# A change to a kernel

A Trainium2 kernel in Tile. Each change is traced through the code before it is run; then its result is given, and at the end why.

## The inputs

From the reference program:

~~~python
kernel_name = 'mk_decoder_preln_d1_seqx_r4_c10cc1'
~~~

The reference program's inputs, by name, type and shape:

~~~text
x: float32 [2, 512, 1024]
pos_BxS: int32 [2, 512]
ctx_1024: float32 [2, 1024, 256]
L0_attn_q_weight: float32 [1024, 1024]
L0_attn_q_scale: float32 [1024]
L0_attn_k_weight: float32 [256, 1024]
L0_attn_k_scale: float32 [256]
L0_attn_v_weight: float32 [256, 1024]
L0_attn_v_scale: float32 [256]
L0_attn_o_weight: float32 [1024, 1024]
L0_attn_o_scale: float32 [1024]
L0_xattn_attn_read_w: float32 [256, 3, 4]
L0_xattn_attn_read_g: float32 [768]
L0_xattn_attn_read_b: float32 [768]
L0_xattn_qkv_w: float32 [3, 256, 256]
L0_xattn_attn_wod_w: float32 [264, 256]
L0_xattn_attn_wab_w: float32 [112, 256]
L0_xattn_attn_wab_b: float32 [112]
L0_xattn_attn_du_w: float32 [256, 8]
L0_xattn_attn_du_b: float32 [256]
L0_xattn_mlp_read_w: float32 [256, 2, 4]
L0_xattn_mlp_read_g: float32 [512]
L0_xattn_mlp_read_b: float32 [512]
L0_xattn_mlp_wod_w: float32 [264, 1024]
L0_xattn_mlp_wab_w: float32 [112, 1024]
L0_xattn_mlp_wab_b: float32 [112]
L0_xattn_mlp_du_w: float32 [256, 8]
L0_xattn_mlp_du_b: float32 [256]
L0_ffn_gate: float32 [8, 16]
L0_ffn_kernel: float32 [1024, 1024]
L0_ffn_bias: float32 [1024]
L0_ffn_lora_A: float32 [16, 32, 1024]
L0_ffn_lora_B: float32 [16, 1024, 32]
L0_ffn_lora_A_shared: float32 [32, 1024]
L0_ffn_lora_B_shared: float32 [1024, 32]
~~~

## The kernel

This version passes the check below. Parts that the changes do not touch are left out, as marked.

~~~python
import math
from contextlib import ExitStack
import numpy as np
import concourse.bass as bass
import concourse.tile as tile
from concourse import mybir
from concourse.masks import make_identity
from concourse._compat import with_exitstack
F32 = mybir.dt.float32
BF16 = mybir.dt.bfloat16
I32 = mybir.dt.int32
AF = mybir.ActivationFunctionType
ALU = mybir.AluOpType
AX = mybir.AxisListType
P = 128
NB = 2
S = 512
NT = S // P
D = 1024
ND = D // P
H = 256
NOUT = H + 112 + 8
EPS = 1e-5
TWO_PI = 2.0 * math.pi
def _head_bits(v, bits):
    m, e = math.frexp(v)
    return math.ldexp(math.trunc(m * 2.0**bits), e - bits)
def _centred(v):
    return v - TWO_PI * round(v / TWO_PI)
def chain(*streams):
    for stream in streams:
        yield from stream
class Kernel:
    def __init__(self, ctx, tc, a, out):
        self.tc, self.nc, self.a, self.out = tc, tc.nc, a, out
        e = ctx.enter_context
        self.cp = e(tc.tile_pool(name="const", bufs=1))
        self.sb = e(tc.tile_pool(name="sb", bufs=1))
        self.ps = e(tc.tile_pool(name="ps", bufs=1, space=bass.MemoryType.PSUM))
        dram = e(tc.tile_pool(name="dram", bufs=1, space=bass.MemoryType.DRAM))
        self.kept = [[dram.tile([P, D], F32, name=f"kept{b}{q}") for q in range(NT)] for b in range(NB)]
# ... lines 42 to 45 left out
        self.deferred = []
    def together(self, *streams):
        for _ in self.merged(*streams):
            pass
# ... lines 50 to 67 left out
    def part(self, stream, time):
        while time > 0:
            piece = next(stream, None)
            if piece is None:
                return
            yield piece
            time -= piece[0] if isinstance(piece, tuple) else piece
    def lanes(self, streams, limit):
        waiting, going = list(streams), []
        while waiting or going:
            while waiting and len(going) < limit:
                going.append([waiting.pop(0), self.now])
            lane = next((g for g in going if g[1] <= self.now), None)
            if lane is None:
                yield 0.0, min(g[1] for g in going) - self.now
                continue
            piece = next(lane[0], None)
            if piece is None:
                going.remove(lane)
                continue
            t, pause = piece if isinstance(piece, tuple) else (piece, 0.0)
            lane[1] = self.now + t + pause
            yield t
    def flush(self):
        for step in self.deferred:
            step()
        self.deferred = []
    def _name(self, what):
        self.n += 1
        return f"{self.stage}_{what}_{self.n}"
    def slab(self, shape, dtype=F32):
        return self.sb.tile(shape, dtype, tag="slab", name=self._name("slab"), bufs=12)
    def probs(self, shape, dtype=F32):
        return self.sb.tile(shape, dtype, tag="probs", name=self._name("probs"), bufs=4)
    def page(self, shape):
        return self.sb.tile(shape, F32, tag="page", name=self._name("page"), bufs=8)
    def row(self, shape, dtype=F32):
        return self.sb.tile(shape, dtype, tag="row", name=self._name("row"), bufs=10)
    def small(self, shape, tag, bufs=4):
        return self.sb.tile(shape, F32, tag=tag, name=self._name(tag), bufs=bufs)
    def const(self, shape, what, dtype=F32, tag=None):
        return self.cp.tile(shape, dtype, tag=tag or what, name=what)
    def bank(self, shape, dtype=F32):
        return self.ps.tile(shape, dtype, tag="bank", name=self._name("bank"), bufs=2)
    def pair(self):
        return self.ps.tile([P, 2, 512], F32, tag="pair", name=self._name("pair"), bufs=3)
    def pin(self, instruction):
        self.tc.keep_in_program_order(instruction)
    def mm(self, *args, **kw):
        self.pin(self.nc.tensor.matmul(*args, **kw))
    def turn_block(self, dst, src, ident):
        self.pin(self.nc.tensor.transpose(dst, src, ident))
    def evacuate(self, dst, src, by=None):
        self.turn += 1
        if by == "vector" or by is None and self.turn % 2:
            self.nc.vector.tensor_copy(dst, src)
        else:
            self.nc.scalar.copy(dst, src)
    def accumulate(self, dst, pairs):
        last = len(pairs) - 1
        for i, (l, r) in enumerate(pairs):
            self.mm(dst, lhsT=l, rhs=r, start=i == 0, stop=i == last)
    def accumulating(self, dst, pairs, each, step=8):
        last = len(pairs) - 1
        for i, (l, r) in enumerate(pairs):
            self.mm(dst, lhsT=l, rhs=r, start=i == 0, stop=i == last)
            if (i + 1) % step == 0 or i == last:
                yield each * (i % step + 1)
            if i + 1 == 2 * step:
                self.flush()
    def load(self, dst, src):
        self.tc.keep_in_program_order(self.nc.sync.dma_start(out=dst, in_=src))
    def exp_and_log(self):
        self.tc.keep_in_program_order(
            self.nc.scalar.preload_act_table_set("natural_log_exp_and_others")
        )
    def constants(self):
        nc = self.nc
        self.ident = self.const([P, P], "ident")
        make_identity(nc, self.ident)
        self.ident16 = self.const([P, P], "ident16", BF16)
        nc.vector.tensor_copy(self.ident16, self.ident)
        self.ones = self.const([P, P], "ones")
        nc.gpsimd.memset(self.ones, 1.0)
        self.ones16 = self.const([P, P], "ones16", BF16)
        nc.gpsimd.memset(self.ones16, 1.0)
        self.late = []
        for i, sign in enumerate((1, -1)):
            m = self.const([P, P], f"late{i}", BF16)
            nc.gpsimd.memset(m, 0.0)
            nc.gpsimd.affine_select(
                out=m, in_=m, compare_op=ALU.is_ge, fill=-1e30,
                base=0, pattern=[[-sign, P]], channel_multiplier=sign,
            )
            self.late.append(m)
        self.parts = [self.const([P, NT, 4, 32], f"parts{i}", BF16) for i in range(2)]
        for t in self.parts:
            nc.gpsimd.memset(t, 0.0)
        self.flip = 0
        self.eps = self.const([P, 1], "eps")
        nc.gpsimd.memset(self.eps, EPS)
        self.eye = self.const([P, 32], "eye")
        nc.vector.tensor_reduce(
            self.eye, self.ident.rearrange("p (j r) -> p r j", j=4), AX.X, ALU.add
        )
    def nan_to_num(self, dst, y, then=None):
        nc = self.nc
        m = self.row(list(y.shape))
        nc.gpsimd.tensor_scalar(dst, y, 1e6, -1e6, ALU.min, ALU.max)
        nc.gpsimd.tensor_scalar(m, y, 0.0, 0.0, ALU.mult, ALU.is_equal)
        def rest():
            self.pin(nc.vector.scalar_tensor_tensor(dst, y, 0.0, dst, ALU.max, ALU.min))
            nc.vector.copy_predicated(dst, m.bitcast(I32), y)
            if then:
                then()
        self.deferred.append(rest)
    def statistics(self, parts, n=1):
        nc = self.nc
        mv = self.small([P, n, 2], f"mv{n}")
        for o in range(n):
            st = self.small([P, 2, 6], "st")
            for i, piece in enumerate(parts[o]):
                nc.vector.bn_stats(st[:, i, :], piece)
            nc.vector.bn_aggr(mv[:, o, :], st[:, : len(parts[o])])
        r = self.small([P, n], f"rstd{n}")
        nc.scalar.activation(r, mv[:, :, 1], AF.Ln, bias=self.eps)
        nc.scalar.activation(r, r, AF.Exp, scale=-0.5)
        return mv, r
    def normalised(self, x):
        mv, r = self.statistics([[x[:, :512], x[:, 512:]]])
        self.nc.vector.tensor_scalar(x, x, mv[:, 0, 0:1], r, ALU.subtract, ALU.mult)
        return mv, r
    def transposes(self, src, g):
        t = self.bank([P, 4, P])
        for i in range(4):
            c = 4 * g + i
            self.turn_block(t[:, i, :], src[:, c * P : (c + 1) * P], self.ident)
        return t
    def transposed(self, dst, src):
        for g in range(2):
            self.evacuate(dst[:, 4 * g : 4 * g + 4, :], self.transposes(src, g))
    def addends(self, d, src):
        nc = self.nc
        rest = self.row(list(src.shape))
        nc.scalar.copy(d[0], src)
        nc.vector.tensor_tensor(rest, src, d[0], ALU.subtract)
        nc.scalar.copy(d[1], rest)
        nc.gpsimd.tensor_tensor(d[2], rest, d[1], ALU.subtract)
    def scores(self, lhs, rhs, width, stop):
        s = [self.pair() for _ in range(2)]
        for j in (2, 0, 1, 3):
            self.mm(
                s[j // 2][:, j % 2, width], lhsT=lhs(j), rhs=rhs(j), start=True, stop=stop
            )
        return s
    def maxima(self, q, k, causal, done, before):
        nc = self.nc
        mx = self.small([P, NT, 4], "mx")
        for qt in range(NT):
# ... lines 227 to 248 left out
        def turned():
            yield 0.0
            t = self.bank([P, NT, P], BF16)
            for qt in range(NT):
                self.turn_block(t[:, qt, :], parts[:, qt].rearrange("p j i -> p (j i)"), self.ident16)
            shift = self.sb.tile([P, S], BF16, tag="shift", name=self._name("shift"), bufs=8)
            nc.scalar.copy(shift, t.rearrange("p a b -> p (a b)"))
            done.append(shift)
            yield 0.4
        return turned()
    def attention(self, groups, operands, scale, causal):
        nc = self.nc
        ops = {}
        def probabilities(g, kt):
            if kt == 0:
                ops[g] = operands(g)
            q, k, _, shift, _ = ops[g]
            q0 = kt * P if causal else 0
            s = self.scores(
                lambda j: k(j, kt * P, (kt + 1) * P), lambda j: q(j, q0, S), slice(q0, S), False
            )
            for j in range(4):
                if causal:
                    self.mm(
                        s[j // 2][:, j % 2, q0 : q0 + P], lhsT=self.ident16, rhs=self.late[1],
                        start=False, stop=False,
                    )
            for j in range(4):
                r = slice(32 * j, 32 * j + 3)
                self.mm(
                    s[j // 2][:, j % 2, q0:], lhsT=self.ones16[r, :], rhs=shift[r, q0:], start=False, stop=True
                )
            p = self.probs([P, 4, S])
            for pr in range(2):
                nc.scalar.activation(p[:, 2 * pr : 2 * pr + 2, q0:], s[pr][:, :, q0:], AF.Exp, scale=scale)
            return p
        width = [1 - kt / NT if causal else 1 for kt in range(NT)]
        steps = [(g, kt) for g in range(groups) for kt in range(NT)]
        later = probabilities(*steps[0])
        before = iter(())
        yield 1.6
        for n, (g, kt) in enumerate(steps):
# ... lines 291 to 294 left out
            if kt == 0:
                out = self.bank([P, S])
            q0 = kt * P if causal else 0
            v = ops[g][2]
            for j in range(4):
                self.mm(
                    out[32 * j : 32 * j + 32, q0:], lhsT=v(kt, j), rhs=p[:, j, q0:],
                    start=kt == 0, stop=kt == NT - 1,
                )
            yield 1.1 * width[kt]
            t = next(before, None)
            if not causal and kt:
                for h in (slice(0, 2), slice(2, 4)):
                    self.pin(nc.vector.tensor_tensor(p[:, h, :], held[:, h, :], p[:, h, :], ALU.add))
            held = p
            if t is not None:
                yield t[0]
            if kt == NT - 1:
                av = self.row([P, S])
                nc.scalar.copy(av, out)
                before = self.finish(ops.pop(g)[4], av, None if causal else held)
        yield from before
    def finish(self, dst, av, added):
        nc = self.nc
        yield 0.0, 5.0
        if added is None:
            sums, at = av, 16
        else:
            t = self.bank([P, S])
            for j in range(4):
                self.mm(
                    t[32 * j : 32 * j + 32, :], lhsT=self.ones[:, :32], rhs=added[:, j, :], start=True, stop=True
                )
            sums, at = self.row([P, S]), 0
            nc.scalar.copy(sums, t)
            yield 1.1, 1.0
        t = self.bank([P, S])
        for qt in range(NT):
            self.turn_block(t[:, qt * P : (qt + 1) * P], sums[:, qt * P : (qt + 1) * P], self.ident)
        inv = self.small([P, NT, 4], "inv")
        self.pin(nc.vector.reciprocal(inv, t.rearrange("p (a j i) -> p a j i", a=NT, i=32)[:, :, :, at]))
        wide = self.row([P, NT, 4, 32])
        self.pin(nc.vector.tensor_copy(wide, inv.unsqueeze(3).to_broadcast([P, NT, 4, 32])))
        yield 0.5, 1.5
        t = self.bank([P, S])
        for qt in range(NT):
            self.turn_block(
                t[:, qt * P : (qt + 1) * P], wide[:, qt].rearrange("p j i -> p (j i)"), self.ident
            )
        dst(av, t)
        yield 0.5, 0.0
    def binary_weights(self, w, dst, chunk, first, scalar):
        nc = self.nc
        col = slice(first + chunk, first + chunk + 1)
        wn = self.page([P, D])
        self.load(wn, w[chunk * P : (chunk + 1) * P, :])
        yield 0.0, 3.0
        if scalar:
            size = self.row([P, D], BF16)
            self.pin(nc.scalar.activation(size, wn, AF.Abs, accum_out=self.mean[:, col]))
        else:
            nc.vector.tensor_reduce(self.mean[:, col], wn, AX.X, ALU.add, apply_absolute_value=True)
        nc.vector.tensor_scalar(self.mean[:, col], self.mean[:, col], 1.0 / D, 1e-8, ALU.mult, ALU.max)
        inv = self.small([P, 1], "inv_mean")
        nc.vector.reciprocal(inv, self.mean[:, col])
        yield 0.0, 4.0
        sg = self.row([P, D], BF16)
        self.pin(nc.scalar.activation(sg, wn, AF.Sign, scale=inv))
        nc.vector.tensor_tensor(self.cs[:, col], self.mean[:, col], self.wscale[:, col], ALU.mult)
        yield 0.0, 3.0
        t = self.bank([P, ND, P], BF16)
        for i in range(ND):
            self.turn_block(t[:, i, :], sg[:, i * P : (i + 1) * P], self.ident16)
        self.evacuate(dst, t)
        yield 0.6, 1.0
    def scale_rows(self, dst, first, n):
        for g in range(0, n, 4):
            m = min(4, n - g)
            t = self.bank([P, 4, P])
            for i in range(m):
                dg = self.row([P, P])
                c = first + g + i
                self.nc.vector.tensor_scalar(dg, self.ident, self.cs[:, c : c + 1], None, ALU.mult)
                self.mm(t[:, i, :], lhsT=self.ones, rhs=dg, start=True, stop=True)
            self.evacuate(dst[:, g * P : (g + m) * P], t[:, :m, :].rearrange("p a b -> p (a b)"))
            yield 0.3 * m
    def split_inputs(self, b, xt):
        def tile_of(q):
            x = self.page([P, D])
            self.load(x, self.a["x"][b * S + q * P : b * S + (q + 1) * P, :])
            self.normalised(x)
            yield 0.0, 8.0
            for g in range(2):
                t = self.transposes(x, g)
                self.addends([d[:, 4 * g : 4 * g + 4, q * P : (q + 1) * P] for d in xt], t)
                yield 0.4, 2.0
        return self.lanes([tile_of(q) for q in range(NT)], NT)
    def projections(self, b, xt, w):
        nc = self.nc
        qs = [self.slab([P, 4, S]) for _ in range(2)]
        kv = self.slab([P, 2, 2, S])
        v = kv[:, 1].rearrange("p a (c d) -> p (a c) d", d=H)
        self.qkv[b] = (qs, kv, v)
        def features(dst, cols, col):
            t = self.bank([P, S])
            yield from self.accumulating(
                t, [(cols(i), xt[n][:, i, :]) for i in range(ND) for n in range(3)], 0.217
            )
            y = self.row([P, S])
            nc.scalar.activation(y, t, AF.Copy, scale=self.cs[:, col : col + 1])
            self.nan_to_num(dst, y)
# ... lines 406 to 428 left out
    def group(self, b, g):
        qs, kv, v = self.qkv[b]
        kr = self.row([P, S])
        r0 = 32 * (g % 4)
        for j in range(4):
            self.load(kr[32 * j : 32 * j + 32, :], kv[r0 : r0 + 32, 0, g // 4, :])
        return (
            lambda j, lo, hi: qs[g // 4][32 * j : 32 * j + 32, g % 4, lo:hi],
            lambda j, lo, hi: kr[32 * j : 32 * j + 32, lo:hi],
            lambda t, j: v[:, t, 32 * g : 32 * g + 32],
        )
    def maxima_1(self, b):
        self.shifts[b] = []
        later = self.group(b, 0)
        left = iter(())
        for g in range(8):
            q, k, _ = later
            if g < 7:
                later = self.group(b, g + 1)
            left = yield from self.maxima(q, k, False, self.shifts[b], left)
        yield 0.0, 4.0
        yield from left
    def attention_1(self, b):
        nc = self.nc
        at = [self.slab([P, ND, S], BF16) for _ in range(3)]
        self.at[b] = at
        later = {0: self.group(b, 0)}
        def operands(g):
            if g < 7:
                later[g + 1] = self.group(b, g + 1)
            def normalised(av, inv):
                nc.vector.tensor_tensor(av, av, inv, ALU.mult)
                self.addends([d[:, g, :] for d in at], av)
            return *later.pop(g), self.shifts[b][g], normalised
        return self.attention(8, operands, 1.0 / math.sqrt(32.0), False)
    def output_weights(self):
        self.wo = [self.slab([P, ND, 512], BF16) for _ in range(2)]
        yield from self.lanes(
            [
                self.binary_weights(self.a["o_weight"], self.wo[c // 4][:, :, (c % 4) * P : (c % 4 + 1) * P], c, 12, True)
                for c in range(8)
            ],
            2,
        )
        self.co = self.const([P, D], "co")
        yield from self.scale_rows(self.co, 12, 8)
    def output_1(self, b):
        nc = self.nc
        at = self.at[b]
        for q in range(NT):
            x = self.page([P, D])
            self.load(x, self.a["x"][b * S + q * P : b * S + (q + 1) * P, :])
            for h in range(2):
                cols = slice(h * 512, (h + 1) * 512)
                t = self.bank([P, 512])
                yield from self.accumulating(
                    t,
                    [(at[n][:, i, q * P : (q + 1) * P], self.wo[h][:, i, :]) for i in range(ND) for n in range(3)],
                    0.217,
                )
                y = self.row([P, 512])
                nc.vector.tensor_tensor(y, t, self.co[:, cols], ALU.mult)
                clean = self.row([P, 512])
                def added(x=x, cols=cols, clean=clean, q=q, last=h == 1):
                    nc.gpsimd.tensor_tensor(x[:, cols], x[:, cols], clean, ALU.add)
                    if last:
                        self.load(self.kept[b][q][:, :], x)
                self.nan_to_num(clean, y, added)
        yield 0.0, 4.0
        self.flush()
    def tokens(self, b, q):
        return self.x[b][q // 2][:, q % 2, :]
    def rotations(self):
        nc, a = self.nc, self.a
        T = NB * NT
# ... lines 504 to 506 left out
        used = 0
        def taken(*shape):
            nonlocal used
            n = math.prod(shape)
            used += n
            t = work[:, used - n : used]
            return t if len(shape) == 1 else t.rearrange("p (a b) -> p a b", b=shape[1])
        posf = taken(T)
        nc.vector.tensor_copy(posf, pos)
        inv = taken(8)
# ... lines 517 to 524 left out
        N = T * 8
        magic = 1.5 * 2.0**23
        def rounded(dst, src, scale):
            nc.vector.tensor_scalar(dst, src, scale, magic, ALU.mult, ALU.add)
            nc.vector.tensor_scalar(dst, dst, -magic, None, ALU.add)
        def add_scaled(dst, x, scale, y):
            nc.vector.scalar_tensor_tensor(dst, x, scale, y, ALU.mult, ALU.add)
        parts = taken(3, N)
        n = taken(3, N)
# ... lines 534 to 541 left out
        nc.vector.tensor_scalar(parts[:, 2, :], high, e1, None, ALU.mult)
        small = taken(N)
        nc.vector.tensor_scalar(small, low, d - d1, None, ALU.mult)
        add_scaled(small, high, e - e1, small)
        c1 = _head_bits(TWO_PI, 12)
        c2 = _head_bits(TWO_PI - c1, 12)
        c3 = TWO_PI - c1 - c2
        def reduce_turns(x, n):
            rounded(n, x, 1.0 / TWO_PI)
            for c in (c1, c2, c3):
                add_scaled(x, n, -c, x)
        reduce_turns(parts, n)
        r = parts[:, 0, :]
        for y in (parts[:, 1, :], parts[:, 2, :], small):
            nc.vector.tensor_tensor(r, r, y, ALU.add)
        reduce_turns(r, n[:, 0, :])
        top = 3.1415925
        nc.vector.tensor_scalar(r, r, top, -top, ALU.min, ALU.max)
        sc = self.const([P, 3, N], "rotations")
        q = parts[:, 1, :]
        nc.vector.scalar_tensor_tensor(q, r, -1.0, r, ALU.mult, ALU.min)
        nc.vector.tensor_scalar(q, q, 0.5 * math.pi, None, ALU.add)
        yield 0.0, 150.0
        self.pin(nc.scalar.activation(sc[:, 0, :], r, AF.Sin))
        self.pin(nc.scalar.activation(sc[:, 1, :], q, AF.Sin))
        self.exp_and_log()
        nc.vector.tensor_scalar(sc[:, 2, :], sc[:, 0, :], -1.0, None, ALU.mult)
        self.sincos = sc
    def rotation_table(self, b):
        nc = self.nc
        toks = slice(b * NT, (b + 1) * NT)
        sin, cos, neg = (self.sincos[:, i, :].rearrange("p (t f) -> p t f", f=8)[:, toks, :] for i in range(3))
        table = self.slab([P, 3, S])
        for kind, rows in enumerate(((cos, cos, neg, sin), (cos, cos, cos, cos), (neg, sin, neg, sin))):
            pat = self.row([P, NT, 4, 4, 8])
            for i, what in enumerate(rows):
                nc.gpsimd.tensor_copy(pat[:, :, :, i, :], what.unsqueeze(2).to_broadcast([P, NT, 4, 8]))
            pat = pat.rearrange("p t s i f -> p (t s i f)")
            self.evacuate(table[:, kind, :].rearrange("p (t n) -> p t n", n=P), self.transposes(pat, 0))
            yield 0.5
        self.table[b] = table
    def read(self, x, w, gb, nout, dst, q):
        nc = self.nc
        xt = self.page([P, ND, P])
        for g in range(2):
            self.evacuate(xt[:, 4 * g : 4 * g + 4, :], self.transposes(x, g))
            yield 0.5, 0.5 + g
        n = nout * 32
        yn = self.page([P, nout, 2, 4, 32])
        for h in range(2):
            t = self.bank([P, 4, nout, 32])
            for c in range(4):
                self.mm(
                    t[:, c].rearrange("p o h -> p (o h)"), lhsT=xt[:, 4 * h + c, :], rhs=w[:, 4 * h + c, :],
                    start=True, stop=True,
                )
            self.evacuate(yn[:, :, h].rearrange("p o c h -> p c o h"), t)
            yield n / 128 * 1.0, 0.5 + 5.5 * h
        rows = [yn[:, o].rearrange("p a c h -> p (a c h)") for o in range(nout)]
        mv, rstd = self.statistics([[r] for r in rows], nout)
        for o in range(nout):
            nc.vector.tensor_scalar(
                rows[o], rows[o], mv[:, o, 0:1], rstd[:, o : o + 1], ALU.subtract, ALU.mult
            )
        yield 0.0, 3.0
        yn = yn.rearrange("p o a c h -> p (o a c h)")
        for g in range(0, 2 * nout, 4):
            m = min(4, 2 * nout - g)
            t = self.bank([P, 4, P])
            for i in range(m):
                self.turn_block(t[:, i, :], yn[:, (g + i) * P : (g + i + 1) * P], self.ident)
            for i in range(m):
                c = g + i
                self.turn += 1
                o = dst(c)[:, q * P : (q + 1) * P]
                if self.turn % 2:
                    nc.vector.tensor_scalar(
                        o, t[:, i, :], gb[:, 0, c : c + 1], gb[:, 1, c : c + 1], ALU.mult, ALU.add
                    )
                else:
                    nc.scalar.activation(
                        o, t[:, i, :], AF.Identity, scale=gb[:, 0, c : c + 1], bias=gb[:, 1, c : c + 1]
                    )
            yield 0.12 * m, 0.5
    def state_weights(self):
        a = self.a
        self.wr1 = self.const([P, 8, 96], "read1", tag="read")
        self.load(self.wr1, a["read1"])
        self.gb1 = self.const([P, 2, 6], "gain1")
        self.load(self.gb1, a["gain1"])
    def state_inputs(self, b):
        nc = self.nc
        yield from self.rotation_table(b)
        ys = [self.page([P, 2, S]) for _ in range(3)]
        self.norm[b] = {}
        def tile_of(q):
            x = self.page([P, D])
            self.load(x, self.kept[b][q][:, :])
            mv, r = self.normalised(x)
            keep = self.small([P, 2], "norm", bufs=8)
            nc.vector.tensor_copy(keep[:, 1:2], r)
            nc.vector.tensor_scalar(keep[:, 0:1], mv[:, 0, 0:1], r, -1.0, ALU.mult, ALU.mult)
            self.norm[b][q] = keep
            yield 0.0, 8.0
            yield from self.read(x, self.wr1, self.gb1, 3, lambda c: ys[c // 2][:, c % 2, :], q)
        yield from self.lanes([tile_of(q) for q in range(NT)], 2)
        yield 0.0, 1.0
        table = self.table[b]
        qq = self.slab([P, 4, S])
        kk = self.slab([P, 4, S])
        v = self.slab([P, NT, 512])
        for kind, (y, dst) in enumerate(((ys[0], qq), (ys[1], kk), (ys[1], None))):
            w = self.page([P, 2, 512])
            self.load(w, self.a["proj"][:, kind])
            for g in range(4):
                t = self.bank([P, S])
                self.accumulate(t, [(w[:, i, g * P : (g + 1) * P], y[:, i, :]) for i in range(2)])
                to = self.row([P, S]) if dst is None else dst[:, g, :]
                nc.vector.tensor_tensor(to, t, table[:, kind, :], ALU.mult)
                if dst is None:
                    nc.gpsimd.tensor_tensor(kk[:, g, :], kk[:, g, :], to, ALU.add)
                yield 1.7
        w = self.page([P, 2, H])
        self.load(w, self.a["values"])
        nc.gpsimd.memset(v.rearrange("p q (h i) -> p q h i", i=32)[:, :, :, 16:], 1.0)
        for q in range(NT):
            t = self.bank([P, H])
            self.accumulate(t, [(ys[2][:, i, q * P : (q + 1) * P], w[:, i, :]) for i in range(2)])
            self.evacuate(
                v[:, q, :].rearrange("p (h i) -> p h i", i=32)[:, :, :16], t.rearrange("p (h i) -> p h i", i=16)
            )
            yield 0.9
        self.state[b] = [
            (
                lambda j, lo, hi, g=g: qq[32 * j : 32 * j + 32, g, lo:hi],
                lambda j, lo, hi, g=g: kk[32 * j : 32 * j + 32, g, lo:hi],
                lambda t, j, g=g: v[:, t, (4 * g + j) * 32 : (4 * g + j + 1) * 32],
            )
            for g in range(4)
        ]
    def maxima_2(self, b):
        self.shifts[b] = []
        left = iter(())
        for g in range(4):
            q, k, _ = self.state[b][g]
            left = yield from self.maxima(q, k, True, self.shifts[b], left)
        yield 0.0, 4.0
        yield from left
    def attention_2(self, b):
        at = self.slab([P, 4, S])
        self.at[b] = at
        def operands(g):
            return (
                *self.state[b][g],
                self.shifts[b][g],
                lambda av, inv: self.nc.vector.tensor_tensor(at[:, g, :], av, inv, ALU.mult),
            )
        return self.attention(4, operands, 0.25, True)
    def write_weights(self, n, nk):
        a = self.a
        w = [self.slab([P, 4, NOUT]) for _ in range(nk // 4)]
        for i, t in enumerate(w):
            self.load(t, a[f"write{n}"][:, 4 * i : 4 * i + 4])
        if n not in self.small_weights:
            bias = self.const([P, 112], f"bias{n}")
            self.load(bias, a[f"bias{n}"].partition_broadcast(P))
            du = self.const([9, H], f"du{n}")
            self.load(du, a[f"du{n}"])
            self.small_weights[n] = bias, du
        return w, *self.small_weights[n]
# ... lines 712 to 749 left out
    def write(self, hs, delta, spa, out, g, bskip):
# ... lines 751 to 763 left out
        nc.scalar.activation(m, m, AF.Exp, scale=-1.0)
# ... lines 765 to 783 left out
        nc.gpsimd.tensor_tensor(hs[:, :, 3], hs[:, :, 3], k, ALU.add)
    def write_1(self, b):
        nc = self.nc
        self.x[b] = [self.slab([P, 2, D]) for _ in range(2)]
        weights = self.write_weights(1, 4)
        for q in range(NT):
            keep = self.norm[b][q]
            xs = self.tokens(b, q)
            self.load(xs, self.kept[b][q][:, :])
            nc.scalar.activation(xs, xs, AF.Identity, scale=keep[:, 1:2], bias=keep[:, 0:1])
        yield from self.write_all(b, lambda i: self.at[b][:, i, :], 4, weights)
    def mlp_weights(self):
        a = self.a
        self.wr2 = self.const([P, 8, 64], "read2", tag="read")
        self.load(self.wr2, a["read2"])
        self.gb2 = self.const([P, 2, 4], "gain2")
        self.load(self.gb2, a["gain2"])
    def mlp_inputs(self, b):
        if b == 0:
            self.mlp_weights()
        gu = self.gu[b] = [self.page([P, 2, S]) for _ in range(2)]
        yield from self.lanes(
            [
                self.read(self.tokens(b, q), self.wr2, self.gb2, 2, lambda c: gu[c // 2][:, c % 2, :], q)
                for q in range(NT)
            ],
            2,
        )
    def mlp(self, b):
        nc = self.nc
        gu = self.gu[b]
        mt = self.mt[b] = [(self.slab if b else self.probs)([P, 4, S]) for _ in range(2)]
        def context(c):
            cx = self.row([P, 4, P])
            self.load(cx, self.a["ctx"][:, :, c * P : (c + 1) * P])
            return cx
        ahead = [context(0), context(1)]
        yield 0.0, 4.0
        for c in range(ND):
            cx = ahead.pop(0)
            if c + 2 < ND:
                ahead.append(context(c + 2))
            t = self.pair()
            for h in range(2):
                self.accumulate(t[:, h, :], [(cx[:, 2 * h + i, :], gu[h][:, i, :]) for i in range(2)])
            sg = self.row([P, S])
            nc.scalar.activation(sg, t[:, 0, :], AF.Silu)
            nc.vector.tensor_tensor(mt[c // 4][:, c % 4, :], t[:, 1, :], sg, ALU.mult)
            yield 3.4
        self.exp_and_log()
    def write_2(self, b):
        nc = self.nc
        mt = self.mt[b]
        if b == 0:
            self.w2 = self.write_weights(2, ND)
        yield from self.write_all(b, lambda i: mt[i // 4][:, i % 4, :], ND, self.w2)
        for q in range(NT):
            xs = self.tokens(b, q)
            kept = self.page([P, D])
            self.load(kept, self.kept[b][q][:, :])
            nc.gpsimd.tensor_tensor(xs, xs, kept, ALU.add)
    def factors(self):
        nc, a = self.nc, self.a
        gate = self.const([P, 4, 8], "gate")
        gt = a["gate"].rearrange("(c j) b -> j c b", j=4)
        for j in range(4):
            self.load(gate[32 * j : 32 * j + 32], gt[j : j + 1].to_broadcast([32, 4, 8]))
        gm = self.page([P, 4, 8, 32])
        for c in range(4):
            nc.vector.tensor_tensor(
                gm[:, c],
                gate[:, c, :].unsqueeze(2).to_broadcast([P, 8, 32]),
                self.eye.unsqueeze(1).to_broadcast([P, 8, 32]),
                ALU.mult,
            )
        gm = gm.rearrange("p c b r -> p c (b r)")
        la = [self.probs([P, 2, D]) for _ in range(2)]
        for i in range(2):
            self.load(la[i], a["lora_A"][:, 2 * i : 2 * i + 2])
        yield 0.0, 10.0
        self.ae = self.slab([P, ND, 256])
        for i in range(0, ND, 2):
            t = self.bank([P, 2, 256])
            for k in range(2):
                self.accumulate(
                    t[:, k, :], [(la[c // 2][:, c % 2, (i + k) * P : (i + k + 1) * P], gm[:, c, :]) for c in range(4)]
                )
                yield 1.8
            self.evacuate(self.ae[:, i : i + 2, :], t)
        lb = [self.probs([P, 2, D]) for _ in range(2)]
        for i in range(2):
            self.load(lb[i], a["lora_B"][:, 2 * i : 2 * i + 2])
        self.be = self.slab([P, 2, D])
        for b in range(2):
            for h in range(2):
                t = self.bank([P, 512])
                self.accumulate(
                    t,
                    [
                        (gm[:, c, b * P : (b + 1) * P], lb[c // 2][:, c % 2, h * 512 : (h + 1) * 512])
                        for c in range(4)
                    ],
                )
                self.evacuate(self.be[:, b, h * 512 : (h + 1) * 512], t)
                yield 3.4
    def dense_weights(self):
        nc, a = self.nc, self.a
        sa = self.page([P, D])
        self.load(sa, a["shared_A"])
        sbt = self.page([P, D])
        self.load(sbt, a["shared_B"])
        self.wk = []
        for h in range(2):
            for g in range(2):
                cols = slice(h * 512, (h + 1) * 512)
                w = self.probs([P, 4, 512])
                self.load(w, a["kernel"][g * 512 : (g + 1) * 512, cols].rearrange("(i p) o -> p i o", p=P))
                yield 0.0, 8.0
                t = [self.pair() for _ in range(2)]
                for j in range(4):
                    r = slice(32 * j, 32 * j + 32)
                    i = 4 * g + j
                    self.mm(
                        t[j // 2][:, j % 2, :], lhsT=sa[r, i * P : (i + 1) * P], rhs=sbt[r, cols], start=True, stop=True
                    )
                for k in range(2):
# ... lines 910 to 912 left out
                yield 1.8
        self.bias = self.page([P, D])
        self.load(self.bias, a["bias"].partition_broadcast(P))
    def dense(self, b):
        nc = self.nc
        xt = [self.slab([P, 4, S]) for _ in range(2)]
        def tile_of(q):
            xs = self.tokens(b, q)
            mv, r = self.statistics([[xs[:, :512], xs[:, 512:]]])
            xn = self.page([P, D])
            nc.vector.tensor_scalar(xn, xs, mv[:, 0, 0:1], r, ALU.subtract, ALU.mult)
            nc.gpsimd.tensor_tensor(xs, xs, self.bias, ALU.add)
            yield 0.0, 5.0
            for g in range(2):
                self.evacuate(xt[g][:, :, q * P : (q + 1) * P], self.transposes(xn, g))
                yield 0.4, 0.5
        yield from self.lanes([tile_of(q) for q in range(NT)], 2)
# ... lines 930 to 941 left out
        for q in range(NT):
# ... lines 943 to 945 left out
            for h in range(2):
                cols = slice(h * 512, (h + 1) * 512)
                yield from self.accumulating(
                    t[:, h, :],
                    [(xt[i // 4][:, i % 4, toks], self.wk[2 * h + i // 4][:, i % 4, :]) for i in range(ND)]
                    + [(axe[slot, :], self.be[slot, b, cols])],
                    0.86, 3,
                )
            y = self.page([P, D])
            nc.vector.tensor_tensor(
                y.rearrange("p (h n) -> p h n", h=2), t, self.tokens(b, q).rearrange("p (h n) -> p h n", h=2), ALU.add
            )
            self.load(self.out[b * S + q * P : b * S + (q + 1) * P, :], y)
    def build(self):
        a = self.a
        self.small_weights = {}
        self.qkv, self.shifts, self.at, self.x = {}, {}, {}, {}
        self.table, self.norm, self.state, self.mt, self.gu = {}, {}, {}, {}, {}
        self.constants()
        self.exp_and_log()
        self.wscale = self.const([P, 20], "wscale")
        self.load(self.wscale, a["w_scales"])
        self.mean = self.const([P, 20], "mean")
        self.cs = self.const([P, 20], "cs")
        xt = [[make([P, ND, S], BF16) for _ in range(3)] for make in (self.slab, self.probs)]
        wkv = self.slab([P, ND, 512], BF16)
        wq = [self.slab([P, ND, 512], BF16) for _ in range(2)]
        self.cv = self.const([P, H], "cv")
        keys = self.lanes(
            [
                self.binary_weights(a[n], wkv[:, :, at + c * P : at + (c + 1) * P], c, first, n == "v_weight")
                for n, first, at in (("k_weight", 8, 0), ("v_weight", 10, H))
                for c in range(2)
            ],
# ... lines 980 to 983 left out
                self.binary_weights(a["q_weight"], wq[c // 4][:, :, (c % 4) * P : (c % 4 + 1) * P], c, 0, c % 2 == 1)
                for c in range(8)
            ],
            2,
        )
        self.together(
            ("inputA", self.split_inputs(0, xt[0]), 1.0), ("keys", chain(keys, self.scale_rows(self.cv, 10, 2)), 0.8)
        )
        w = (wq, wkv)
        first = self.projections(0, xt[0], w)
        self.together(("projA", self.part(first, 30.0), 1.0), ("queries", queries, 0.3))
        maxima = self.maxima_1(0)
        self.together(
            ("projA", first, 1.0), ("maxA", self.part(maxima, 14.0), 0.42), ("inputB", self.split_inputs(1, xt[1]), 0.2)
        )
        self.together(
            ("projB", self.projections(1, xt[1], w), 1.0), ("maxA", maxima, 0.45), ("wo", self.output_weights(), 0.2)
        )
        self.together(("attA", self.attention_1(0), 1.0), ("rot", self.rotations(), 1.0))
        self.together(("outA", self.output_1(0), 1.0), ("maxB", self.maxima_1(1), 1.0))
        self.state_weights()
        self.together(("attB", self.attention_1(1), 1.0), ("stateA", self.state_inputs(0), 0.5))
        self.together(("outB", self.output_1(1), 1.0), ("maxC", self.maxima_2(0), 0.35))
        self.together(("attC", self.attention_2(0), 0.6), ("stateB", self.state_inputs(1), 1.0))
        self.together(
            ("factor", self.factors(), 1.0), ("maxD", self.maxima_2(1), 0.6), ("writeA", self.write_1(0), 0.8)
        )
        self.together(("attD", self.attention_2(1), 1.0), ("readA", self.mlp_inputs(0), 0.5))
        self.together(("mlpA", self.mlp(0), 1.0), ("writeB", self.write_1(1), 0.9))
        self.together(("writeC", self.write_2(0), 1.0), ("readB", self.mlp_inputs(1), 0.5))
        dense = chain(self.dense_weights(), self.dense(0))
        self.together(("mlpB", self.mlp(1), 1.0), ("denseA", self.part(dense, 16.0), 0.6))
        self.together(("writeD", self.write_2(1), 1.0), ("denseA", dense, 1.0))
        self.together(("denseB", self.dense(1), 1.0))
@with_exitstack
def kernel_body(ctx: ExitStack, tc: tile.TileContext, a, out):
    Kernel(ctx, tc, a, out).build()
def _columns(v):
    return v.reshape(-1, P).T
def _rows(w):
    return w.reshape(-1, P, w.shape[1]).transpose(1, 0, 2)
def _read_blocks(w):
    o = w.shape[1]
    blocks = np.zeros((8, 32, 4, o, 32), w.dtype)
    for h in range(32):
        blocks[:, h, :, :, h] = w.reshape(8, 32, o, 4)[:, h].transpose(0, 2, 1)
    return blocks.reshape(8, P, o * 32).transpose(1, 0, 2)
def _slots(w, order):
    halves = w.reshape(16, 2, 8, H)
    slots = np.zeros((16, 4, 8, H), w.dtype)
    for i, half in enumerate(order):
        slots[:, i] = halves[:, half]
    return _rows(slots.reshape(512, H).T)
def _write(wod, wab, slotted):
    w = np.concatenate([wod[:H], wab, wod[H:]]).T
    if slotted:
        full = np.zeros((16, 32, NOUT), w.dtype)
        full[:, :16] = w.reshape(16, 16, NOUT)
        w = full.reshape(512, NOUT)
    return _rows(w)
def _layout(inputs):
    g = {k: np.asarray(v) for k, v in inputs.items()}
    at, xa, ff = "L0_attn_", "L0_xattn_", "L0_ffn_"
    qkv = g[xa + "qkv_w"]
    a = {
        "x": g["x"].reshape(NB * S, D),
        "pos": _columns(g["pos_BxS"].reshape(-1)),
        "ctx": g["ctx_1024"].transpose(0, 2, 1).reshape(4, P, D).transpose(1, 0, 2),
        "w_scales": np.concatenate([_columns(g[at + f"{n}_scale"]) for n in "qkvo"], axis=1),
        "read1": _read_blocks(g[xa + "attn_read_w"]),
        "read2": _read_blocks(g[xa + "mlp_read_w"]),
        "gain1": np.stack([_columns(g[xa + f"attn_read_{n}"]) for n in "gb"], axis=1),
        "gain2": np.stack([_columns(g[xa + f"mlp_read_{n}"]) for n in "gb"], axis=1),
        "proj": np.stack(
            [
# ... lines 1059 to 1076 left out
        "shared_A": np.tile(g[ff + "lora_A_shared"], (4, 1)),
        "shared_B": np.tile(g[ff + "lora_B_shared"].T, (4, 1)),
# ... lines 1079 to 1082 left out
def kernel(**inputs):
# ... lines 1084 to 1087 left out
    for name, v in _layout(inputs).items():
        arrays[f"in_{name}_dram"] = v
        args[name] = nc.dram_tensor(
            f"in_{name}_dram", v.shape, mybir.dt.from_np(v.dtype), kind="ExternalInput"
        ).ap()
    out = nc.dram_tensor("out_0_dram", (NB * S, D), F32, kind="ExternalOutput").ap()
# ... lines 1094 to 1098 left out
~~~

## The check

Each version is built for the chip and then run in the instruction-level simulator with its race detector on. The run must end, and the outputs must be finite and agree with the reference within bounds. A version can fail by a data race, a semaphore race, a deadlock, NaN or inf, wrong values, a read of memory that it has not written, or a refusal by the build. The simulator fills memory that was never written with NaN and refuses most reads of bytes that still belong to an earlier tile. Tile gives a tile its slot at its first write; tiles of one tag take their slots in the order in which the code first writes them, while other ready work may be reordered; a deadlock over slots is found when the kernel is built.

## Change 1, to the kernel above

~~~diff
--- before.py
+++ after.py
@@ -164,6 +164,11 @@
         for t in self.parts:
             nc.gpsimd.memset(t, 0.0)
         self.flip = 0
+        self.spread = self.const([P, P], "spread")
+        nc.vector.tensor_copy(
+            self.spread.rearrange("p (j i) -> p j i", j=4),
+            self.ident.rearrange("p (j i) -> p j i", j=4)[:, :, 16:17].to_broadcast([P, 4, 32]),
+        )
         self.eps = self.const([P, 1], "eps")
         nc.gpsimd.memset(self.eps, EPS)
         self.eye = self.const([P, 32], "eye")
@@ -317,32 +322,19 @@
     def finish(self, dst, av, added):
         nc = self.nc
         yield 0.0, 5.0
+        t = self.bank([P, S])
         if added is None:
-            sums, at = av, 16
+            self.mm(t, lhsT=self.spread, rhs=av, start=True, stop=True)
         else:
-            t = self.bank([P, S])
             for j in range(4):
                 self.mm(
                     t[32 * j : 32 * j + 32, :], lhsT=self.ones[:, :32], rhs=added[:, j, :], start=True, stop=True
                 )
-            sums, at = self.row([P, S]), 0
-            nc.scalar.copy(sums, t)
-            yield 1.1, 1.0
-        t = self.bank([P, S])
-        for qt in range(NT):
-            self.turn_block(t[:, qt * P : (qt + 1) * P], sums[:, qt * P : (qt + 1) * P], self.ident)
-        inv = self.small([P, NT, 4], "inv")
-        self.pin(nc.vector.reciprocal(inv, t.rearrange("p (a j i) -> p a j i", a=NT, i=32)[:, :, :, at]))
-        wide = self.row([P, NT, 4, 32])
-        self.pin(nc.vector.tensor_copy(wide, inv.unsqueeze(3).to_broadcast([P, NT, 4, 32])))
-        yield 0.5, 1.5
-        t = self.bank([P, S])
-        for qt in range(NT):
-            self.turn_block(
-                t[:, qt * P : (qt + 1) * P], wide[:, qt].rearrange("p j i -> p (j i)"), self.ident
-            )
-        dst(av, t)
-        yield 0.5, 0.0
+        inv = self.row([P, S])
+        nc.scalar.activation(inv, t, AF.Ln)
+        nc.scalar.activation(inv, inv, AF.Exp, scale=-1.0)
+        yield 1.1, 1.0
+        dst(av, inv)
     def binary_weights(self, w, dst, chunk, first, scalar):
         nc = self.nc
         col = slice(first + chunk, first + chunk + 1)
@@ -580,16 +572,34 @@
             self.evacuate(table[:, kind, :].rearrange("p (t n) -> p t n", n=P), self.transposes(pat, 0))
             yield 0.5
         self.table[b] = table
-    def read(self, x, w, gb, nout, dst, q):
-        nc = self.nc
-        xt = self.page([P, ND, P])
-        for g in range(2):
-            self.evacuate(xt[:, 4 * g : 4 * g + 4, :], self.transposes(x, g))
-            yield 0.5, 0.5 + g
+    def halves(self, dst, src):
+        n = dst.shape[1] // 2
+        self.nc.vector.tensor_copy(dst[:, :n], src[:, :n])
+        self.nc.scalar.copy(dst[:, n:], src[:, n:])
+    def read(self, x, w, gb, nout, dst, q, wide=False):
+        nc = self.nc
         n = nout * 32
-        yn = self.page([P, nout, 2, 4, 32])
+        if wide:
+            room = self.probs([P, 2, D])
+            xt = room[:, 0].rearrange("p (b t) -> p b t", b=ND)
+            yn = room[:, 1, : 8 * n].rearrange("p (o a c h) -> p o a c h", o=nout, a=2, c=4)
+        else:
+            xt = self.page([P, ND, P])
+            yn = self.page([P, nout, 2, 4, 32])
+        if wide:
+            t = self.pair().rearrange("p a (b t) -> p (a b) t", b=4)
+            for i in range(ND):
+                self.turn_block(t[:, i, :], x[:, i * P : (i + 1) * P], self.ident)
+            self.halves(xt, t)
+            yield 1.2, 1.2
+        else:
+            for g in range(2):
+                self.evacuate(xt[:, 4 * g : 4 * g + 4, :], self.transposes(x, g))
+                yield 0.5, 0.5 + g
+        ts = self.pair() if wide else None
         for h in range(2):
-            t = self.bank([P, 4, nout, 32])
+            t = ts[:, h, : 4 * n] if wide else self.bank([P, 4 * n])
+            t = t.rearrange("p (c o h) -> p c o h", c=4, o=nout)
             for c in range(4):
                 self.mm(
                     t[:, c].rearrange("p o h -> p (o h)"), lhsT=xt[:, 4 * h + c, :], rhs=w[:, 4 * h + c, :],
@@ -605,9 +615,10 @@
             )
         yield 0.0, 3.0
         yn = yn.rearrange("p o a c h -> p (o a c h)")
-        for g in range(0, 2 * nout, 4):
-            m = min(4, 2 * nout - g)
-            t = self.bank([P, 4, P])
+        per = 8 if wide else 4
+        for g in range(0, 2 * nout, per):
+            m = min(per, 2 * nout - g)
+            t = self.pair().rearrange("p a (b t) -> p (a b) t", b=4) if wide else self.bank([P, 4, P])
             for i in range(m):
                 self.turn_block(t[:, i, :], yn[:, (g + i) * P : (g + i + 1) * P], self.ident)
             for i in range(m):
@@ -629,10 +640,10 @@
         self.load(self.wr1, a["read1"])
         self.gb1 = self.const([P, 2, 6], "gain1")
         self.load(self.gb1, a["gain1"])
-    def state_inputs(self, b):
-        nc = self.nc
-        yield from self.rotation_table(b)
-        ys = [self.page([P, 2, S]) for _ in range(3)]
+    def state_inputs(self, b, wide):
+        nc = self.nc
+        both = self.slab([P, 2, 2, S])
+        ys = [both[:, 0], both[:, 1], self.page([P, 2, S])]
         self.norm[b] = {}
         def tile_of(q):
             x = self.page([P, D])
@@ -643,7 +654,7 @@
             nc.vector.tensor_scalar(keep[:, 0:1], mv[:, 0, 0:1], r, -1.0, ALU.mult, ALU.mult)
             self.norm[b][q] = keep
             yield 0.0, 8.0
-            yield from self.read(x, self.wr1, self.gb1, 3, lambda c: ys[c // 2][:, c % 2, :], q)
+            yield from self.read(x, self.wr1, self.gb1, 3, lambda c: ys[c // 2][:, c % 2, :], q, wide)
         yield from self.lanes([tile_of(q) for q in range(NT)], 2)
         yield 0.0, 1.0
         table = self.table[b]
@@ -857,7 +868,7 @@
                 ALU.mult,
             )
         gm = gm.rearrange("p c b r -> p c (b r)")
-        la = [self.probs([P, 2, D]) for _ in range(2)]
+        la = [self.slab([P, 2, D]) for _ in range(2)]
         for i in range(2):
             self.load(la[i], a["lora_A"][:, 2 * i : 2 * i + 2])
         yield 0.0, 10.0
@@ -870,7 +881,7 @@
                 )
                 yield 1.8
             self.evacuate(self.ae[:, i : i + 2, :], t)
-        lb = [self.probs([P, 2, D]) for _ in range(2)]
+        lb = [self.slab([P, 2, D]) for _ in range(2)]
         for i in range(2):
             self.load(lb[i], a["lora_B"][:, 2 * i : 2 * i + 2])
         self.be = self.slab([P, 2, D])
@@ -1002,12 +1013,13 @@
         self.together(("attA", self.attention_1(0), 1.0), ("rot", self.rotations(), 1.0))
         self.together(("outA", self.output_1(0), 1.0), ("maxB", self.maxima_1(1), 1.0))
         self.state_weights()
-        self.together(("attB", self.attention_1(1), 1.0), ("stateA", self.state_inputs(0), 0.5))
-        self.together(("outB", self.output_1(1), 1.0), ("maxC", self.maxima_2(0), 0.35))
-        self.together(("attC", self.attention_2(0), 0.6), ("stateB", self.state_inputs(1), 1.0))
         self.together(
-            ("factor", self.factors(), 1.0), ("maxD", self.maxima_2(1), 0.6), ("writeA", self.write_1(0), 0.8)
-        )
+            ("attB", self.attention_1(1), 1.0), ("table", chain(self.rotation_table(0), self.rotation_table(1)), 0.1)
+        )
+        self.together(("outB", self.output_1(1), 1.0), ("stateA", self.state_inputs(0, True), 1.0))
+        self.together(("maxC", self.maxima_2(0), 0.4), ("stateB", self.state_inputs(1, False), 1.0))
+        self.together(("attC", self.attention_2(0), 1.0), ("factor", self.factors(), 0.6))
+        self.together(("maxD", self.maxima_2(1), 1.0), ("writeA", self.write_1(0), 0.8))
         self.together(("attD", self.attention_2(1), 1.0), ("readA", self.mlp_inputs(0), 0.5))
         self.together(("mlpA", self.mlp(0), 1.0), ("writeB", self.write_1(1), 0.9))
         self.together(("writeC", self.write_2(0), 1.0), ("readB", self.mlp_inputs(1), 0.5))
~~~

### Trace

1. Hunks in the diff's order.
- `constants`: new const `spread`, [128,128] fp32, 512 bytes per partition, copied on VectorE from `ident`.
- `finish`: one `bank` tile instead of two or three. The `sums` and `wide` rows and the `inv` small go; a row `inv` comes, made by Ln then Exp(scale=-1).
- `halves`/`read`: the wide form takes one `probs` tile for `xt` and `yn`, and `pair` tiles instead of banks.
- `state_inputs`: no rotation table; `ys[0]` and `ys[1]` sit in one slab `both`, `ys[2]` in a page.
- `factors`: `la`, `lb` move from `probs` to `slab`.
- `build`: the table goes with attB, stateA with outB, maxC with stateB, attC with factors, maxD with writeA.

2. Does `spread` select the right sums? `ident...[:, :, 16:17].to_broadcast([P, 4, 32])` gives spread[p, 32j+i] = 1 only for p = 32j+16. The product lhsT.T @ rhs puts av[32j+16] on rows 32j..32j+31. In the causal case `v[..., 16:]` is memset to 1.0, so row 16 is the sum of its head. For j=0 that is row 16, for j=3 row 112, as the old `at = 16` took. Closed by the `16:17` slice and that memset.

3. Is 1/sum right as exp(-ln(sum))? Non-causal sums come from `self.ones[:, :32]` times `added[:, j, :]`, each on its own 32 output partitions. Sums of exponentials are positive. The Trainium skill's ScalarE page lists a set holding both exp and ln, and `statistics` uses the same pair. `dst` now takes two SBUF operands on VectorE, both starting at partition 0. Values hold.

4. `finish` order: first `next` yields (0.0, 5.0), second makes `t`, `inv` and yields 1.1, third runs `dst` and ends. In attention `t = next(before, None)` runs at kt=0, 1, 2 of the next group. The third returns None and `if t is not None` skips the yield. `before` is replaced only at kt=3, after `dst`. Fine.

5. Wide `read` shapes with nout=3: n=96; `room[:, 1, :768]` fits in 1024 and splits as 3·2·4·32. `ts[:, h, :384]` fits one 512-word bank for each h. The pair view "p a (b t) -> p (a b) t" has stride 128 across both banks, giving 8 blocks; the last loop has per=8, m=6. `halves` reads blocks 0-3 on VectorE and 4-7 on ScalarE, different banks. Each small matmul has start=True and never accumulates, so clearing bits in the bank harms nothing. `room` is written by `halves` before the matmuls read `xt`, and `yn` by both evacuations before `statistics`. Closed.

6. Pools in outB with stateA. Pairs: two lanes, at most one each, out of 3. Probs: two rooms out of 4, and attB is over. Banks: `output_1` holds one across yields; `state_inputs` projections take one and drain it before each yield, so 2. Pages: two `x` from outB, `ys[2]`, two lane `x`, later the `w` pages; under 8. In stateB the narrow lanes have x plus xt, then xt plus yn, so about 5.

7. Slabs, 12 slots. attB: qkv1 3, wo 2, at1 3, tables 2 = 10. outB/stateA: at1 3, wo 2, tables 2, both 1, qq/kk/v 3 = 11. stateB: 8. attC with factors: states 6, `at` 1, la 2, ae 1, lb 2 = 12; `be` needs a slot that `la` frees, and the readers of `la` precede `be` on TensorE. No cycle there.

8. Space: growth is the 512 bytes of `spread`, less the `inv` smalls. The total cannot be formed, since `write` and `rotations` are partly left out.

9. Banks in attC with factors. `bank` has `bufs=2`. Attention does `out = self.bank([P, S])` at kt=0 and frees it by `nc.scalar.copy(av, out)` after the kt=3 matmuls, so `out` holds one slot across every yield from the one to the other. Factors does `t = self.bank([P, 2, 256])`, then for k=0 `accumulate` and `yield 1.8`, for k=1 `accumulate` and `yield 1.8`, and only then `evacuate`. So `t` is held at every suspension of the ae phase: 8 yields, 14.4 time units. `finish` for group g asks for a bank at kt=1 of group g+1, when `out` of g+1 is live. Is that a third tile against two slots?

10. Follow one case. Factor is suspended after k=0 of i=0: slot A holds factor `t`. Attention group 1, kt=0, writes `out` into slot B. At kt=1 `finish` issues `self.mm(t, lhsT=self.spread, ...)`, whose first write needs a slot. Slot B is freed by the copy after group 1's kt=3 matmuls; slot A by the evacuate after factor's k=1 matmuls. Both sets come later in code, and `mm` pins every matmul with `keep_in_program_order`. TensorE cannot pass the spread matmul, and neither release can come before it. That is a cycle.

11. Does it always close? If factor is suspended after k=1, all of its matmuls already stand ahead on TensorE. The evacuate is unpinned and may run early, freeing slot A. So only a `finish` falling between k=0 and k=1 locks. `finish` matmuls with a live next `out` come for g=0, 1, 2; the one for g=3 comes after the last `out`.

12. Timing: factor pieces are 1.8 at weight 0.6 after a pause of 10; the ae phase covers several attention pieces. The printed `1.1 * width[kt]` amounts sum to 2.75 per group, plus score time in left-out lines, so two or three `finish` calls probably land in the phase, each about as likely in the bad half as the good one. `merged` is left out, so the exact interleave is not settled.

13. Was such a pairing present before? attC ran with stateB, whose banks are drained inside each piece. Factors ran with maxD, whose `turned` takes one bank in a piece, and with writeA. The new pairing is the first printed one with two banks held across yields plus a third request. The old pairings therefore do not cover it.

14. Other builds: maxD with writeA loses a competitor. `norm` has 8 bufs for 8 tiles. The tables are written before stateA reads `self.table[b]`. No second fault.

15. Weighing: arithmetic, shapes and the other pools close. The likely failure is a slot cycle on `bank` in attC with factors, met at build. It depends on the merge timing, with two or three chances of being struck, so a deadlock is forecast with a fair remainder for a pass. In that case the riskiest access is the spread matmul's first write of `t`, saved by the unpinned evacuate.

Verdict before the run: it deadlocks (chance of passing: 36 in 100).

### Result

The version deadlocked.

~~~text
DeadlockException: Deadlock detected!
Tile attC_bank_1116_5845 (needed by I-5846, InstMatmult from kernel.py::117) is waiting for a slot of tag 'bank' of pool 'ps' (bufs=2); all of that tag's slots are held by attC_bank_1108_5793, factor_bank_1115_5840.
If the tiles on a line above must be live at the same time, raise bufs= for their tag or give some of them another tag.
  line 1106, in kernel: with tile.TileContext(nc) as tc:
~~~

## Trying a fix

Step 10 found it: attC_bank_1116_5845 is the tile of `finish`, whose spread matmul I-5846 waits; attC_bank_1108_5793 is the live `out`, and factor_bank_1115_5840 is the factor `t` suspended between its halves. The repair here is to evacuate `t` before `factors` yields.

~~~diff
--- before.py
+++ after.py
@@ -880,6 +880,6 @@
                     t[:, k, :], [(la[c // 2][:, c % 2, (i + k) * P : (i + k + 1) * P], gm[:, c, :]) for c in range(4)]
                 )
-                yield 1.8
             self.evacuate(self.ae[:, i : i + 2, :], t)
+            yield 3.6
         lb = [self.slab([P, 2, D]) for _ in range(2)]
         for i in range(2):
~~~

Both halves and the evacuation of each `ae` bank now stand in one piece, so only `out` spans a suspension and `finish` can take the other of the two slots. The `be` loop already drains before it yields. No tile or byte is added. The changed interleave still meets twelve slabs, with `be` waiting on `la`, whose readers come earlier. Left-out lines, and values that the deadlock hid, remain the risk. Chance of passing: 80 in 100.

The patched version passed the check.

The run confirms that moving the yield behind the evacuation removes the cycle and that no second fault was hidden; slabs and values pass too. It does not settle the left-out `merged`, and the patched version was not run on a chip. The patch cures the fault for the check. It gives up the suspension between the two halves. A `pair` tile for the factor `t` is another place, untried; `bufs=3` is not, since two banks and three pairs fill all eight.

## Why change 1 failed

A pinned first write that waits for a slot must not stand ahead of pinned work on which the release of every slot of its tag depends. The two slots of `bank` and the pinned order come from the code. In the passing kernel before the change, attC ran with `state_inputs`, whose printed banks are evacuated before their yields, so at most `out` was held there across a suspension.

On a chip. The build stops while the instructions are being ordered, so no program exists and nothing reaches a chip.

The trace in hindsight. Steps 9 and 10 decided it. Step 11's narrowing to a suspension between k=0 and k=1 agrees with the message, which does not print k.

Step 12 was a guess resting on the left-out `merged`; the result settles that the interleave strikes.

To carry over. When a change pairs streams anew under one small slot tag, count the tiles each holds across its yields, and check that no pinned first write needs a slot while every release of one depends on work pinned behind that write. A release that is later in the code but unpinned, and whose inputs are already issued, can still come first.
